# A change to a kernel

A Trainium2 kernel in Tile. Each change is traced through the code before it is run; then its result is given, and at the end why.

## The inputs

The reference program's inputs, by name, type and shape:

~~~text
x: float32 [4, 96, 64, 64]
L0_conv_ln_g: float32 [2, 96]
L0_conv_ln_b: float32 [2, 96]
L0_conv_in_w: float32 [2, 96, 384]
L0_conv_conv_w: float32 [2, 192, 4]
L0_conv_conv_b: float32 [2, 192]
L0_conv_xproj_w: float32 [2, 192, 38]
L0_conv_dt_w: float32 [2, 6, 192]
L0_conv_dt_b: float32 [2, 192]
L0_conv_A_log: float32 [2, 192, 16]
L0_conv_Dp: float32 [2, 192]
L0_conv_out_w: float32 [2, 192, 96]
L0_conv_gp_w: float32 [96, 96]
L0_conv_gp_b: float32 [96]
L0_conv_fus_w: float32 [96, 192]
L0_conv_fus_b: float32 [96]
L0_conv_bn_g: float32 [96]
L0_conv_bn_b: float32 [96]
L1_conv_norm_w: float32 [96]
L1_conv_in_proj_w: float32 [643, 96]
L1_conv_conv_w: float32 [448, 4]
L1_conv_conv_b: float32 [448]
L1_conv_dt_bias: float32 [3]
L1_conv_A_log: float32 [3]
L1_conv_D: float32 [3]
L1_conv_gnorm_w: float32 [192]
L1_conv_out_proj_w: float32 [96, 192]
L2_conv_ln_g: float32 [2, 96]
L2_conv_ln_b: float32 [2, 96]
L2_conv_in_w: float32 [2, 96, 384]
L2_conv_conv_w: float32 [2, 192, 4]
L2_conv_conv_b: float32 [2, 192]
L2_conv_xproj_w: float32 [2, 192, 38]
L2_conv_dt_w: float32 [2, 6, 192]
L2_conv_dt_b: float32 [2, 192]
L2_conv_A_log: float32 [2, 192, 16]
L2_conv_Dp: float32 [2, 192]
L2_conv_out_w: float32 [2, 192, 96]
L2_conv_gp_w: float32 [96, 96]
L2_conv_gp_b: float32 [96]
L2_conv_fus_w: float32 [96, 192]
L2_conv_fus_b: float32 [96]
L2_conv_bn_g: float32 [96]
L2_conv_bn_b: float32 [96]
L3_conv_conv_w: float32 [96, 1, 7, 7]
L3_conv_conv_b: float32 [96]
L3_conv_ln_g: float32 [96]
L3_conv_ln_b: float32 [96]
L3_conv_w1: float32 [96, 384]
L3_conv_b1: float32 [384]
L3_conv_w2: float32 [384, 96]
L3_conv_b2: float32 [96]
L3_conv_layer_scale: float32 [96, 1, 1]
~~~

## The kernel

This version passes the check below. Parts that the changes do not touch are left out, as marked.

~~~python
from contextlib import ExitStack
import numpy as np
import concourse.bass as bass
import concourse.tile as tile
from concourse import mybir
from concourse.bass import ds
from concourse.masks import make_identity
from concourse._compat import with_exitstack
F32 = mybir.dt.float32
AF = mybir.ActivationFunctionType
ALU = mybir.AluOpType
AX = mybir.AxisListType
PSUM = bass.MemoryType.PSUM
DRAM = bass.MemoryType.DRAM
B, C, HH, WW = 4, 96, 64, 64
L = HH * WW
P = 128
T = 512
NT = L // T
# ... lines 20 to 25 left out
HALFP = P // 2
HALVES = (slice(0, HALFP), slice(HALFP, P))
# ... lines 28 to 31 left out
NS = L // STEP
D0 = (0, 128, 64)
DI = 192
DST = 128
NH = 3
HD = 64
CONV = DI + 2 * DST
Q = 128
NQ = L // Q
BLK = 1024
QB = BLK // Q
# ... lines 43 to 45 left out
PE_ROWS = 4
HID = 4 * C
class Consts:
    def __init__(self, tc, pool):
# ... lines 50 to 52 left out
        self.ident = pool.tile([P, P], F32, name="ident")
        make_identity(nc, self.ident)
        self.center = pool.tile([C, C], F32, name="center")
        nc.vector.tensor_scalar(self.center, self.ident[:C, :C], -1.0 / C, None, ALU.add)
# ... lines 57 to 85 left out
def layernorm(nc, k, pools, src, dst, g, b, tag="ln"):
    work, psum = pools
# ... lines 88 to 90 left out
    nc.scalar.activation(sq, pc, AF.Square)
# ... lines 92 to 95 left out
    nc.vector.tensor_tensor(dst, pc, rs, ALU.mult)
    nc.gpsimd.tensor_scalar(dst, dst, g, b, ALU.mult, ALU.add)
def mamba_front(tc, k, x_in, pools, wt, parts, c, h, made):
    nc = tc.nc
    work, psum, dram = pools
# ... lines 101 to 104 left out
    def bank(name):
        return psum.tile([P, T], F32, tag="mm", name=name)
    centered, roots = [], []
    for n in range(2):
        xs = x_in[:, ds(n * T, T)]
        pc = bank("pc")[:C]
        nc.tensor.matmul(pc, lhsT=k.center, rhs=xs, start=True, stop=True)
        sq = work.tile([P, T], F32, tag="ua", name="sq", bufs=3)[:C]
        if parts is not None:
            nc.scalar.activation(sq, xs, AF.Copy, accum_out=parts[:, 2 * c + n : 2 * c + n + 1])
        nc.scalar.activation(sq, pc, AF.Square)
        centered.append((pc, sq))
        yield
    for n in range(2):
        pv = psum.tile([P, T], F32, tag="po", name="pv", bufs=1)[:C]
# ... lines 120 to 125 left out
    for n in range(2):
        nc.vector.tensor_tensor(into[n], centered[n][0], roots[n], ALU.mult)
# ... lines 128 to 134 left out
    for j in range(3):
        pu = bank("pu")
# ... lines 137 to 150 left out
    def gate(j):
        pz = bank("pz")
# ... lines 153 to 162 left out
    pd = bank("pd")
    for j in range(3):
        for i in range(2):
            half = ds(HALFP * i, HALFP)
            nc.tensor.matmul(
                pd[half], lhsT=wt["xproj"][half, j], rhs=x[half, j], start=(j == 0), stop=(j == 2),
# ... lines 169 to 172 left out
    rows = dram.tile([P, T], F32, name="rows")
    nc.sync.dma_start(rows, dbl)
# ... lines 175 to 178 left out
    def begin(j):
        pt = bank("pt")
        for i in range(2):
            half = ds(HALFP * i, HALFP)
            nc.tensor.matmul(
                pt[half], lhsT=wt["dt"][half, D0[j] : D0[j] + HALFP], rhs=dbl[half], start=True,
                stop=True,
            )
        pending.append(pt)
# ... lines 188 to 191 left out
    def sized(j):
        nc.gpsimd.tensor_tensor(du[:, j], deltas[j], x[:, j], ALU.mult)
# ... lines 194 to 206 left out
    for i in range(2):
        for q in range(2):
            r = HALFP * i + (QUART if q else RANK + 1)
            nc.sync.dma_start(
                bc[:, q, i], rows[r : r + NST, None].to_broadcast([NST, HEIGHT, T])
# ... lines 212 to 233 left out
class Scan:
# ... lines 235 to 237 left out
        self.work, self.state, self.psum = pools
# ... lines 239 to 249 left out
    def spread(self, g):
# ... lines 251 to 256 left out
        for i in range(GS):
            rows = ds(HALFP * i, HALFP)
            nc.tensor.matmul(
                g["bs"][:, i], lhsT=self.sel["du"][rows, g["half"], g["q"]],
                rhs=g["made"]["du"][rows, g["j"]], start=True, stop=True,
            )
        g["terms"] = g["da"], g["bs"]
    def product(self, g):
        if g["dma"]:
            self.tc.nc.gpsimd.tensor_tensor(g["du"], g["du"], self.b_or_c(g, 0), ALU.mult)
# ... lines 267 to 272 left out
    def scan(self, g):
# ... lines 274 to 276 left out
        if not g["dma"]:
            nc.vector.tensor_tensor(dbx, dbx, self.b_or_c(g, 0), ALU.mult)
# ... lines 279 to 282 left out
        nc.vector.tensor_tensor_scan(out, da, dbx, init, ALU.mult, ALU.add)
        g["hs"] = hs
    def after(self, g):
        nc, hs = self.tc.nc, g["hs"]
        g["hc"] = self.state.tile([P, GS, T], F32, name="hc", bufs=5)
        nc.gpsimd.tensor_tensor(g["hc"], hs, self.b_or_c(g, 1), ALU.mult)
# ... lines 289 to 291 left out
    def sums(self, g, other):
        nc = self.tc.nc
        q, j, made = g["q"], g["j"], g["made"]
        if q == 0:
            made["py"] = self.psum.tile([P, T], F32, tag="py", name="py", bufs=1)
        py = made["py"]
        for x in (other, g):
            for i in range(GS):
                nc.tensor.matmul(
                    py[ds(HALFP * i + QUART * x["half"], QUART)], lhsT=self.sel["sum"][:, q],
                    rhs=x["hc"][:, i], start=(q == 0), stop=(q == NQU - 1),
                )
    def skip(self, g):
        made, j = g["made"], g["j"]
        self.tc.nc.tensor.matmul(
            made["py"], lhsT=g["wt"]["d"][:, j], rhs=made["x"][:, j], start=False, stop=False
        )
    def close(self, g):
        j, made = g["j"], g["made"]
        if j == 0:
            made["y"] = self.work.tile([P, 3, T], F32, name="y", bufs=2)
        self.tc.nc.vector.tensor_tensor(made["y"][:, j], made["py"], made["z"][:, j], ALU.mult)
    def project(self, g, i, *parts):
        nc = self.tc.nc
        half = ds(HALFP * i, HALFP)
        for j in parts:
            if j is None:
                self.po = self.psum.tile([P, T], F32, tag="po", name="po", bufs=1)[:C]
                lhsT, rhs = g["wt"]["of_x"], self.tokens(g, i)
            else:
                lhsT, rhs = g["wt"]["out"][half, j], g["made"]["y"][half, j]
            nc.tensor.matmul(self.po, lhsT=lhsT, rhs=rhs, start=(j is None), stop=(j == 2))
    def keep(self, g, i):
        xs = self.tokens(g, i)
        if g["sub"] == 0:
            self.tc.nc.scalar.copy(xs, self.po)
        else:
            self.fuse(g, i, xs, self.po)
    def run(self, steps, wts, front, first, later):
        units = [(j, q, p) for j in range(3) for q in range(NQU) for p in range(2)]
        made = [first] + [{} for _ in steps[1:]]
        groups = [
            dict(
                b=b, sub=sub, c=c, wt=wts[sub], made=made[n], j=j, q=q, half=p, n=NQU * p + q,
                last=(q == NQU - 1 and p == 1), dma=(p == 1 and (q % 2 == 0 or (j, q) == (2, 1))),
            )
            for n, (b, sub, c) in enumerate(steps) for j, q, p in units
# ... lines 339 to 343 left out
        for n in range(-LEAD, total + 26):
# ... lines 345 to 347 left out
            def at(lag):
                return groups[n - lag] if 0 <= n - lag < total else None
# ... lines 350 to 376 left out
            if (g := at(3)) and g["half"]:
# ... lines 378 to 389 left out
def mamba_weights(nc, act, ident, wpool, w, sub, wt):
# ... lines 391 to 399 left out
    nc.vector.tensor_tensor(
        conv[:C], conv[:C], wt["in"][:, None, :DIN].to_broadcast([C, 4, DIN]), ALU.mult
# ... lines 402 to 405 left out
    for half in HALVES:
        nc.sync.dma_start(xp[half, :, :nb], w["xproj"][sub, :HALFP, :, :nb])
        nc.sync.dma_start(xp[half, :, QUART : QUART + NST], w["xproj"][sub, :HALFP, :, nb:])
# ... lines 409 to 414 left out
    for half in HALVES:
        nc.sync.dma_start(d[half, :, 0], w["d"][sub, :HALFP])
    yield
    wt["d"] = wpool.tile([P, 3, P], F32, name=f"w_dd{sub}")
    nc.vector.tensor_tensor(
        wt["d"], ident[:, None].to_broadcast([P, 3, P]), d.to_broadcast([P, 3, P]), ALU.mult
# ... lines 421 to 430 left out
    for half in HALVES:
        nc.sync.dma_start(wt["out"][half], w["out"][sub, :HALFP])
# ... lines 433 to 437 left out
def mamba_fusion(ctx: ExitStack, tc, k, src, dst, w):
    nc = tc.nc
    one = ctx.enter_context(tc.tile_pool(name="m1", bufs=1))
    chunks = []
    def fetch(parts=1):
# ... lines 443 to 445 left out
        chunks.append(one.tile([C, STEP], F32, name="X", bufs=5))
# ... lines 447 to 452 left out
    work = ctx.enter_context(tc.tile_pool(name="mwork", bufs=1))
    state = ctx.enter_context(tc.tile_pool(name="mstate", bufs=3))
    psum = ctx.enter_context(tc.tile_pool(name="mps", bufs=2, space=PSUM))
    dram = ctx.enter_context(tc.tile_pool(name="mdram", bufs=3, space=DRAM))
# ... lines 457 to 475 left out
    for q in range(NQU):
        pq = psum.tile([P, T], F32, tag="mm", name="pq")[:, :QUART]
        nc.tensor.transpose(pq, sel["du"][:QUART, 0, q], k.ident[:QUART, :QUART])
        nc.vector.tensor_copy(sel["sum"][:, q], pq)
    sums, means, squares = (one.tile([C, B * NT], F32, name=n) for n in ("sums", "means", "sqs"))
    def fuse(g, i, xs, po):
        n = g["b"] * NT + 2 * g["c"] + i
        b = g["b"]
        nc.scalar.activation(
            xs, po, AF.Identity, bias=gb[:, b : b + 1], accum_out=sums[:, n : n + 1]
# ... lines 486 to 488 left out
    def spread_out(g, i):
# ... lines 490 to 493 left out
        nc.scalar.activation(
            sq, xs, AF.Square, bias=means[:, n : n + 1], accum_out=squares[:, n : n + 1]
# ... lines 496 to 501 left out
    wts = [{"one": one7, "of_x": k.ident[:C, :C]}, {"one": one7}]
    for _ in mamba_weights(nc, k.act, k.ident, one, w, 0, wts[0]):
# ... lines 504 to 519 left out
    made = {}
    for _ in front(0, made):
        pass
    def other_weights():
        yield from mamba_weights(nc, k.act, k.ident, one, w, 1, wts[1])
# ... lines 525 to 528 left out
    def folded():
        wts[1]["of_x"] = fus[:, 0]
        for j in range(3):
            pt = psum.tile([P, T], F32, tag="po", name="pt", bufs=1)[:C, :P]
            nc.tensor.transpose(pt, wts[1]["out"][:, j], k.ident)
            turned = work.tile([P, T], F32, tag="ua", name="turned", bufs=3)[:C, :P]
            nc.scalar.copy(turned, pt)
            pw = psum.tile([P, T], F32, tag="po", name="pw", bufs=1)[:, :C]
            nc.tensor.matmul(pw, lhsT=turned, rhs=fus[:, 0], start=True, stop=True)
            nc.scalar.copy(wts[1]["out"][:, j], pw)
            yield
    def pooled_rows(b):
        at = slice(b, b + 1)
        nc.vector.reduce_sum(gsum[:, at], parts[:, b], axis=AX.X)
        yield
        pg = psum.tile([P, T], F32, tag="po", name="pg", bufs=1)[:C, :1]
        nc.tensor.matmul(pg, lhsT=gpw, rhs=gsum[:, at], start=True, stop=True)
        nc.scalar.activation(gp[:, at], pg, AF.Relu, bias=vec[:, 0:1], scale=1.0 / L)
        yield
        pg = psum.tile([P, T], F32, tag="po", name="pg", bufs=1)[:C, :1]
# ... lines 549 to 561 left out
    nc.vector.reduce_sum(mean, sums, axis=AX.X)
    nc.vector.tensor_scalar_mul(mean, mean, n / T)
    nc.vector.tensor_scalar_add(means, means, mean)
    nc.vector.tensor_tensor(means, means, means, ALU.mult)
    nc.vector.reduce_sum(between, means, axis=AX.X)
    nc.vector.reduce_sum(var, squares, axis=AX.X)
    nc.vector.scalar_tensor_tensor(var, between, float(T), var, ALU.mult, ALU.add)
# ... lines 569 to 571 left out
    nc.vector.tensor_tensor(sc, sc, vec[:, 2:3], ALU.mult)
    nc.vector.tensor_tensor(sh, mean, sc, ALU.mult)
# ... lines 574 to 584 left out
HALF_X = QB // 2
class Ssd:
    def __init__(self, ctx, tc, k, src, dst, w):
# ... lines 588 to 590 left out
        one = self.one = ctx.enter_context(tc.tile_pool(name="s1", bufs=1))
        self.work = ctx.enter_context(tc.tile_pool(name="swork", bufs=2))
        self.psum = ctx.enter_context(tc.tile_pool(name="sps", bufs=2, space=PSUM))
        self.dram = ctx.enter_context(tc.tile_pool(name="sdram", bufs=2, space=DRAM))
# ... lines 595 to 600 left out
        self.tri = one.tile([P, 2, Q], F32, name="tri")
        for r, step in enumerate((1, -1)):
            nc.gpsimd.affine_select(
                out=self.tri[:, r], in_=self.ones, compare_op=ALU.is_ge, fill=0.0, base=0,
                pattern=[[step, Q]], channel_multiplier=-step,
            )
        self.mask = one.tile([P, 2, 1, Q], F32, name="mask")
        nc.vector.tensor_scalar(
            self.mask[:, :, 0], self.tri, 1.0, 1e30, ALU.subtract, ALU.mult
        )
        self.xn = [one.tile([C + 1, L + 2 * PAD], F32, name=f"xn{o}") for o in range(2)]
        for x in self.xn:
            nc.vector.memset(x[:C, :PAD], 0.0)
            nc.vector.memset(x[:C, PAD + L :], 0.0)
            nc.gpsimd.memset(x[C : C + 1], 1.0)
        self.pk = None
        self.X = one.tile([C, L], F32, name="X")
# ... lines 618 to 622 left out
    def weights_of(self, w):
        nc, k, one = self.nc, self.k, self.one
        self.inw = one.tile([C + 1, 2 * DI + 2 * DST + NH], F32, name="inw")
        nc.sync.dma_start(self.inw, w["in"])
        conv = self.work.tile([P, 3 * BLK], F32, tag="pk", name="conv")
        conv = conv[:C, : 4 * DI].rearrange("c (k n) -> c k n", k=4)
        nc.sync.dma_start(conv, w["conv_wT"][:, :DI].partition_broadcast(C))
        yield
        xs = self.inw[:C, DI : 2 * DI]
        nc.vector.tensor_tensor(conv, conv, xs[:, None].to_broadcast([C, 4, DI]), ALU.mult)
        self.conv = one.tile([P, 3, DI], F32, name="sconv")
        for i, r0, r1, tap, c0 in PIECES:
            nc.sync.dma_start(self.conv[r0:r1, i], conv[c0 : c0 + r1 - r0, tap])
        self.xbias = one.tile([P, DI], F32, name="xbias")
        nc.sync.dma_start(self.xbias, w["in"][C, DI : 2 * DI].partition_broadcast(P))
        self.bcbias = one.tile([P, 2], F32, name="bcbias")
        nc.sync.dma_start(
            self.bcbias, w["in"][C, 2 * DI : 2 * DI + 2 * DST].rearrange("(q p) -> p q", q=2)
        )
        self.taps = one.tile([P, 2, 4], F32, name="taps")
        for q in range(2):
            of = w["conv_wT"][:, DI + q * DST : DI + (q + 1) * DST]
            nc.sync.dma_start(self.taps[:, q], of.rearrange("k p -> p k"))
        self.ad = one.tile([P, 2, NH], F32, name="ad")
        nc.sync.dma_start(self.ad, w["ad"].partition_broadcast(P))
        self.a = one.tile([P, 1, NH], F32, name="a")
# ... lines 649 to 666 stand in the diff
    def bank(self, tag):
        bufs = {"front": 3, "out": 1}.get(tag, 2)
        return self.psum.tile([P, T], F32, tag=tag, name=tag, bufs=bufs)
    def begin(self):
        nc, k = self.nc, self.k
        rest = self.xn[1][:C]
        for c in range(NT):
            nc.sync.dma_start(self.X[:, ds(c * T, T)], self.raw[0, :, ds(c * T, T)])
            nc.sync.dma_start(rest[:, ds(PAD + c * T, T)], self.res[0, :, ds(c * T, T)])
            if c == 1:
                yield
        self.batch = 0
        rows = self.dram.tile([NH, L], F32, name="dtrows")
        sq, pd = {}, {}
        for n in range(NT + 4):
            if 0 <= (c := n - 4):
                row = self.work.tile([C, T], F32, tag="nsq", name="dtrow")[:NH]
                nc.scalar.copy(row, pd.pop(c))
                nc.scalar.dma_start(rows[:, ds(c * T, T)], row)
            if n < NT:
                x = self.X[:, ds(n * T, T)]
                nc.scalar.activation(x, x, AF.Identity, bias=self.bn[1], scale=self.bn[0])
                nc.vector.tensor_tensor(x, x, rest[:, ds(PAD + n * T, T)], ALU.add)
                sq[n] = self.work.tile([C, T], F32, tag=("nx", "nr")[n % 2], name="sq")
                nc.scalar.activation(sq[n], x, AF.Square)
            if 0 <= (c := n - 1) < NT:
                pv = self.bank("front")[:C]
                nc.tensor.matmul(pv, lhsT=k.mean, rhs=sq[c], start=True, stop=True)
                rsqrt(k.act, sq[c], pv, self.eps)
            if 0 <= (c := n - 2) < NT:
                xn = self.xn[0][:C, ds(PAD + c * T, T)]
                nc.vector.scalar_tensor_tensor(
                    xn, self.X[:, ds(c * T, T)], self.norm, sq.pop(c), ALU.mult, ALU.mult
# ... lines 700 to 702 left out
        return rows
    def rmsnorm(self, b):
        nc, k = self.nc, self.k
        rows = self.dram.tile([NH, L], F32, name="dtrows")
# ... lines 707 to 714 left out
        def residual(n, g):
            nc.vector.tensor_tensor(g["x"], g["x"], g["res"], ALU.add)
        def squared(n, g):
            g["sq"] = self.work.tile([C, T], F32, name="nsq")
            nc.scalar.activation(g["sq"], g["x"], AF.Square)
            nc.scalar.dma_start(self.src[b, :, ds(n * T, T)], g["x"])
        def mean(n, g):
            g["pv"] = self.bank("front")[:C]
# ... lines 723 to 725 left out
        def scaled(n, g):
            xn = self.xn[0][:C, ds(PAD + n * T, T)]
            nc.vector.scalar_tensor_tensor(xn, g["x"], self.norm, g["sq"], ALU.mult, ALU.mult)
        def row(n, g):
            g["pd"] = self.step_rows(0, n)
        def stored(n, g):
            self.store_row(rows, n, g["pd"])
        stages = (load, None, affine, residual, squared, mean, root, scaled, row, stored)
        for m in range(4 * NT + len(stages)):
            for n, g in enumerate(items):
# ... lines 736 to 738 left out
        return rows
    def store_row(self, rows, c, pd):
        row = self.work.tile([C, T], F32, tag="nsq", name="dtrow")[:NH]
        self.nc.scalar.copy(row, pd)
        self.nc.scalar.dma_start(rows[:, ds(c * T, T)], row)
    def turn(self):
        high = T // WW
        xt = self.xn[1][:C, PAD : PAD + L].rearrange("c (w h) -> c h w", w=WW)
        for c in range(NT):
            xn = self.xn[0][:C, ds(PAD + c * T, T)]
            self.nc.gpsimd.tensor_copy(
                xt[:, c * high : (c + 1) * high], xn.rearrange("c (h w) -> c h w", w=WW)
# ... lines 751 to 753 left out
        rows = self.dram.tile([NH, L], F32, name="dtrows")
        for c in range(NT):
            pd = self.step_rows(1, c)
            yield
            self.store_row(rows, c, pd)
            yield
        return rows
    def step_rows(self, o, c):
        pd = self.bank("front")[:NH]
        self.nc.tensor.matmul(
            pd, lhsT=self.inw[:, DI + CONV :], rhs=self.xn[o][:, ds(PAD + c * T, T)],
# ... lines 765 to 767 left out
    def step_sizes(self, rows):
        nc, k = self.nc, self.k
        n = NQ * NH
        x, ua, lg = (
            self.work.tile([n, Q], F32, tag=m, name=m, bufs=1) for m in ("dtx", "ua", "row")
        )
        nc.sync.dma_start(x, rows.rearrange("h (c t) -> c h t", t=Q))
# ... lines 775 to 777 left out
        lo = self.work.tile([C, T], F32, tag="nsq", name="lo")[:n, :Q]
# ... lines 779 to 785 left out
        nc.gpsimd.tensor_tensor(x, x, lg, ALU.add)
        nc.gpsimd.tensor_tensor(x, x, lo, ALU.add)
        yield
        yield
        pt = self.bank("front")[:, :n]
        nc.tensor.transpose(pt, x, k.ident[:n, :n])
        yield
        self.dt = self.work.tile([P, n], F32, name="dt")
        nc.vector.tensor_copy(self.dt, pt)
        yield
    def decays(self, r):
        nc, k, dt = self.nc, self.k, self.dt
        n = NQ * NH
# ... lines 799 to 802 left out
        coef = self.work.tile([P, NQ, 3, NH], F32, name="coef")
        nc.vector.tensor_tensor(
            da.rearrange("p (c h) -> p c h", h=NH), dt.rearrange("p (c h) -> p c h", h=NH),
            self.a.to_broadcast([P, NQ, NH]), ALU.mult,
        )
        yield
        ps = self.bank("front")
# ... lines 810 to 818 left out
        pt = self.bank("front")[:n, :Q]
        nc.tensor.transpose(pt, dac, k.ident)
        yield
        row = self.work.tile([n, Q], F32, name="row", bufs=1)
        nc.vector.tensor_copy(row, pt)
        k.act.exp_ln(wt, wt, AF.Exp)
        yield
        rows = self.dram.tile([n, Q], F32, name="rows")
        nc.sync.dma_start(rows, row)
        nc.vector.tensor_scalar_mul(ndac, dac, -1.0)
        by_chunk = [m.rearrange("p (c h) -> p c h", h=NH) for m in (dt, wt)]
        nc.vector.tensor_copy(coef[:, :, 0], by_chunk[0])
        yield
        nc.vector.tensor_tensor(coef[:, :, 1], by_chunk[1], by_chunk[0], ALU.mult)
        nc.vector.tensor_copy(coef[:, :, 2], self.ad[:, 1:2].to_broadcast([P, NQ, NH]))
        return dict(ndac=ndac, dec=dec, edac=edac, coef=coef, rows=rows)
    def prelude(self, b, o, r):
        if r == 0:
            if (b, o) == (0, 0):
                rows = yield from self.begin()
                yield
            else:
                rows = yield from self.rmsnorm(b) if o == 0 else self.turn()
            self.ready.add((b, o))
            yield from self.step_sizes(rows)
        self.seq[b, o, r] = yield from self.decays(r)
    def stack(self, o, r, blk):
        pk = self.work.tile([P, 3 * BLK], F32, tag="pk", name="pk").rearrange(
            "p (i t) -> p i t", i=3
        )
        for i, r0, r1, tap, c0 in PIECES:
            x = self.xn[o][c0 : c0 + r1 - r0, ds(blk * BLK + (tap if r == 0 else 2 * PAD - tap), BLK)]
            self.nc.sync.dma_start(pk[r0:r1, i], x)
        return pk
    def front(self, b, o, r, blk, made, following):
        nc, k = self.nc, self.k
        xn = self.xn[o]
        base = blk * BLK
        plan = {}
        def at(age, what, *args):
            plan.setdefault(age, []).append((what, args))
        held = {}
        order = range(QB) if r == 0 else range(QB - 1, -1, -1)
        def start():
            made["x"], made["bc"] = [], []
            if r == 1:
                made["z"] = self.z[blk]
            held["pk"] = self.pk
            self.pk = None
        def channels(m):
            p = held["x", m] = self.bank("front")[:, :DI]
            for i in range(3):
                nc.tensor.matmul(
                    p, lhsT=held["pk"][:, i, ds(order[m] * Q, Q)], rhs=self.conv[:, i],
                    start=(i == 0), stop=(i == 2),
                )
        def biased(m):
            half, i = divmod(m, HALF_X)
            if i == 0:
                made["x"].append(self.work.tile([P, HALF_X, DI], F32, name=f"x{half}"))
            nc.vector.tensor_tensor(made["x"][half][:, i], held.pop(("x", m)), self.xbias, ALU.add)
        def project(i):
            q, (m0, m1) = i % 2, PARTS[i // 2]
            t0, n = min(order[m0], order[m1 - 1]) * Q, (m1 - m0) * Q
            p = self.bank("front")
            nc.tensor.matmul(
                p[:, : n + 3], lhsT=self.inw[:C, 2 * DI + q * DST : 2 * DI + (q + 1) * DST],
                rhs=xn[:C, ds(base + t0 + (0 if r == 0 else PAD), n + 3)], start=True, stop=True,
            )
            shifts = [p[:, ds(tap if r == 0 else 3 - tap, n)] for tap in range(4)]
            held["bc", i] = n, shifts
        def begin(i):
            q, (n, shifts) = i % 2, held["bc", i]
            if q == 0:
                made["bc"].append(self.work.tile([P, 2, n], F32, name=f"bc{i // 2}"))
            out = made["bc"][i // 2][:, q]
            held["bc", i] = out, shifts
            nc.vector.tensor_scalar(
                out, shifts[3], self.taps[:, q, 3:4], self.bcbias[:, q : q + 1], ALU.mult, ALU.add
            )
        def convolve(i, tap):
            q, (out, shifts) = i % 2, held["bc", i]
            nc.vector.scalar_tensor_tensor(
                out, shifts[tap], self.taps[:, q, tap : tap + 1], out, ALU.mult, ALU.add
# ... lines 903 to 909 stand in the diff
                    p[:, i * DI : (i + 1) * DI],
                    lhsT=xn[:C, ds(PAD + base + (c + i) * Q, Q)], rhs=self.inw[:C, :DI],
                    start=True, stop=True,
                )
        def gated(c):
            z = made["z"][:, c : c + 2]
            nc.scalar.copy(z.rearrange("p c n -> p (c n)"), held.pop(("z", c)))
        def silu(tiles):
            for n, t in enumerate(tiles):
                k.act.other(t, t, AF.Silu, back=(n == len(tiles) - 1))
        def silu_x():
            silu(made["x"] + [made["z"]] * (r == 0))
        def silu_bc():
            silu(made["bc"])
        def load():
            if following and following[:2] in self.ready:
                self.pk = self.stack(*following[1:])
        def turned(m):
            if m == 0:
                made["bt"] = self.work.tile([P, QB, DST], F32, name="bt")
            p = held["bt", m] = self.bank("front")
            for i in range(4):
                nc.tensor.transpose(
                    p[:, i * Q : (i + 1) * Q], self.part_of(made, r, m + i)[:, 0], k.ident
                )
        def kept(m):
            bt = made["bt"][:, m : m + 4]
            nc.scalar.copy(bt.rearrange("p c n -> p (c n)"), held.pop(("bt", m)))
        at(0, start)
        for m, age in enumerate(XAGES):
            at(age + 1, biased, m)
        for i, age in enumerate(BCAGES):
            at(age + 1, begin, i)
            for tap in range(3):
                at(age + 2 + tap, convolve, i, tap)
        if r == 0:
            for i, age in enumerate(ZAGES):
                at(age + 1, gated, 2 * i)
        for m, age in enumerate(XAGES):
            at(age, channels, m)
        for i, age in enumerate(BCAGES):
            at(age, project, i)
        if r == 0:
            for i, age in enumerate(ZAGES):
                at(age, gates, 2 * i)
        at(24, load)
        at(36, silu_x)
        at(46, silu_bc)
        for m in (0, 4):
            at(57 + m // 4, kept, m)
            at(56 + m // 4, turned, m)
        return plan
    @staticmethod
    def part_of(made, r, m):
        n, (m0, m1) = next((n, x) for n, x in enumerate(PARTS) if m < x[1])
        return made["bc"][n][:, :, ds((m - m0 if r == 0 else m1 - 1 - m) * Q, Q)]
    def sums_to(self, g):
        dr = self.work.tile([P, 2 * NH, Q], F32, name="dr", bufs=3)
        n = (g["blk"] * QB + g["c"] // 2 * 2) * NH
        self.nc.sync.dma_start(
            dr.rearrange("p n t -> p (n t)"),
            self.seq_of(g)["rows"][n : n + 2 * NH].rearrange("n t -> (n t)").partition_broadcast(P),
        )
        g["pair"]["dr"] = dr
# ... lines 974 to 980 stand in the diff
        )
    def decay(self, g):
        seg, n0 = g["seg"], (g["blk"] * QB + g["c"]) * NH
        ndac = self.seq_of(g)["ndac"]
        for h in range(NH):
            self.k.act.exp_ln(seg[:, h], seg[:, h], AF.Exp, bias=ndac[:, n0 + h : n0 + h + 1])
    def scores(self, g, halves):
        bm, cm = (self.part_of(g["made"], g["r"], g["m"])[:, q] for q in range(2))
        g["cb"] = halves[:, 0, :Q]
        self.nc.tensor.matmul(g["cb"], lhsT=bm, rhs=cm, start=True, stop=True)
    def weights(self, g):
        seg = g["seg"]
        self.nc.vector.tensor_tensor(
            seg, seg, g["cb"][:, None].to_broadcast([P, NH, Q]), ALU.mult
        )
    def inputs(self, g):
        c, made = g["c"], g["made"]
        xs = self.work.tile([P, 3, NH, HD], F32, name="xs", bufs=3)
        half, i = divmod(g["m"], HALF_X)
        x = made["x"][half][:, i].rearrange("p (k h d) -> p k h d", k=1, h=NH)
        coef = self.seq_of(g)["coef"][:, g["blk"] * QB + c, :, :, None]
        self.nc.gpsimd.tensor_tensor(
            xs, x.to_broadcast([P, 3, NH, HD]), coef.to_broadcast([P, 3, NH, HD]), ALU.mult
# ... lines 1004 to 1006 left out
    def heads(a):
        return a.rearrange("p (h d) -> p h d", h=NH)
    def by_head(self, g, m):
        n = (g["blk"] * QB + g["c"]) * NH
        return self.seq_of(g)[m][:, n : n + NH, None].to_broadcast([P, NH, HD])
    def state(self, g, halves):
        if g["last"]:
            return
        g["st"] = halves[:, 1, :DI]
# ... lines 1016 to 1018 left out
    def decayed(self, g, before):
        if g["last"]:
            return
        g["prev"] = self.work.tile([P, DI], F32, name="prev", bufs=3)
        if not g["first"]:
            self.nc.gpsimd.tensor_tensor(
                self.heads(g["prev"]), self.heads(before["prev"]), self.by_head(g, "dec"), ALU.mult
            )
    def update(self, g):
# ... lines 1028 to 1031 left out
        else:
            self.nc.vector.tensor_tensor(g["prev"], g["prev"], g["st"], ALU.add)
    def carried(self, g, before):
        g["py"] = self.bank("y")
        if not g["first"]:
            self.nc.tensor.matmul(
                g["py"][:, DI : 2 * DI], lhsT=self.part_of(g["made"], g["r"], g["m"])[:, 1],
                rhs=before["prev"], start=True, stop=True,
            )
    def within(self, g):
        for h in range(NH):
            ch = slice(HD * h, HD * h + HD)
            self.nc.tensor.matmul(
                g["py"][:, ch], lhsT=g["seg"][:, h], rhs=g["xs"][:, 0, ch], start=True, stop=True
            )
    def decayed_out(self, g):
        g["y"] = self.work.tile([P, DI], F32, name="y", bufs=3)
        if not g["first"]:
            self.nc.vector.tensor_tensor(
                self.heads(g["y"]), self.heads(g["py"][:, DI : 2 * DI]), self.by_head(g, "edac"),
                ALU.mult,
            )
    def skip(self, g):
        if not g["first"]:
            self.nc.gpsimd.tensor_tensor(g["y"], g["y"], g["xs"][:, 2], ALU.add)
# ... lines 1057 to 1070 stand in the diff
        k.act.exp_ln(ssq, ssq, AF.Ln, scale=1.0 / DI, bias=k.eps)
        k.act.exp_ln(ssq, ssq, AF.Exp, scale=-0.5)
# ... lines 1073 to 1107 stand in the diff
        parts = [ds(i * BLK, BLK) for i in range(L // BLK)]
        if self.batch is not None:
            for t in parts:
                self.nc.sync.dma_start(self.dst[self.batch, :, t], self.X[:, t])
        if b is not None:
            for t in parts:
                self.nc.sync.dma_start(self.X[:, t], self.src[b, :, t])
        self.batch = b
    def run(self):
        nc = self.nc
        nblk = L // BLK
        steps = [
            (b, o, r, blk if r == 0 else nblk - 1 - blk)
            for b in range(B) for o in range(2) for r in range(2) for blk in range(nblk)
        ]
        made = [{} for _ in steps]
        chunks = []
# ... lines 1125 to 1134 stand in the diff
        def advance(plan, age):
            for what, args in plan.pop(age, ()):
                what(*args)
        preludes = [
            (n, self.prelude(*steps[n][:3])) for n in range(0, len(steps), nblk)
        ]
        first = preludes.pop(0)[1]
        weights = self.weights_of(self.w)
        next(first)
        next(weights)
        next(first)
        next(weights)
        self.pk = self.stack(*steps[0][1:])
        plan = front(0)
        for age in range(60):
            advance(plan, age)
            if age % 2:
# ... lines 1152 to 1159 left out
        for n in range(-8, len(chunks) + 7):
            def at(lag):
                return chunks[n - lag] if 0 <= n - lag < len(chunks) else None
            began = len(traced)
            if (n + AHEAD) % QB == QB - 1 and self.pk is None and (
                m := (n + AHEAD + 1) // QB
            ) < len(steps):
                assert steps[m][:2] in self.ready
                self.pk = self.stack(*steps[m][1:])
            if (n + AHEAD) % QB == 0 and (m := (n + AHEAD) // QB) < len(steps):
                fronts.append((4 * n, front(m)))
            def prepare():
                if n >= 0 and preludes:
                    ahead = 5 if steps[preludes[0][0]][2] == 0 else 2
                    if n // QB >= preludes[0][0] - ahead:
                        if next(preludes[0][1], True):
                            preludes.pop(0)
            def fill(point):
                for start, plan in fronts:
                    advance(plan, 4 * n + point - start)
# ... lines 1180 to 1186 stand in the diff
            if g := at(1):
                self.gate(g)
            if g := at(-1):
                self.decayed(g, at(0))
            if g := at(-3):
                self.decay(g)
            fill(0)
            if g := at(0):
                self.within(g)
            if g := at(-1):
                self.weights(g)
            if g := at(-2):
                self.inputs(g)
            if (g := at(3)) and g["second"]:
                self.scaled(g)
            if g := at(1):
                self.square(g)
            fill(1)
            prepare()
            halves = self.bank("halves").rearrange("p (i n) -> p i n", i=2)
            if g := at(-1):
                self.state(g, halves)
            if g := at(-2):
                self.scores(g, halves)
            if g := at(0):
                self.decayed_out(g)
            if (g := at(2)) and g["second"]:
                self.scale(g)
# ... lines 1215 to 1229 stand in the diff
            for ins in traced[began:]:
                if ins.engine not in engines:
                    continue
                if ins.engine in last:
                    self.tc.add_manual_dep(ins, last[ins.engine].name, IN_ORDER, reason="order")
                last[ins.engine] = ins
        self.switch(None)
@with_exitstack
def ssd(ctx: ExitStack, tc, k, src, dst, w):
    Ssd(ctx, tc, k, src, dst, w).run()
@with_exitstack
def convnext(ctx: ExitStack, tc, k, src, out, w):
    raw, before, (bn_scale, bn_shift), src = src
    nc = tc.nc
    one = ctx.enter_context(tc.tile_pool(name="c1", bufs=1))
    work = ctx.enter_context(tc.tile_pool(name="cwork", bufs=2))
    psum = ctx.enter_context(tc.tile_pool(name="cps", bufs=2, space=PSUM))
    wide, strip, groups = WW + KS - 1, T // WW, C // QUART
# ... lines 1248 to 1253 left out
    def load(n):
        b, half = units[n]
        edges = (0, 8, 16, 24, 32, 35) if half == 0 else (29, 32, 40, 48, 56, 64)
        for y0, y1 in zip(edges, edges[1:]):
            size = (y1 - y0) * WW
            t = ds(y0 * WW, size)
# ... lines 1260 to 1264 left out
            row = y0 + HALF - high * half
            (nc.gpsimd if n else nc.vector).tensor_tensor(
                images[n % 4][:, row : row + y1 - y0, HALF : HALF + WW],
                x.rearrange("c (h w) -> c h w", w=WW), r.rearrange("c (h w) -> c h w", w=WW), ALU.add,
# ... lines 1269 to 1271 left out
    taps = one.tile([P, groups, PE_ROWS, 2], F32, name="taps")
    nc.vector.memset(taps, 0.0)
    kern = one.tile([P, groups, KS * KS], F32, name="kern")
    conv_b = one.tile([P, groups], F32, name="conv_b")
    for s in range(4):
        part = slice(QUART * s, QUART * (s + 1))
        nc.sync.dma_start(kern[part], w["conv"].rearrange("(g c) n -> c g n", g=groups))
        nc.sync.dma_start(conv_b[part], w["vecs"][:, 0].rearrange("(g c) -> c g", g=groups))
        for h in range(2 if s + 4 < KS else 1):
            nc.vector.tensor_copy(
                taps[part, :, :, h],
# ... lines 1283 to 1285 left out
    for s in range(4):
        part = slice(QUART * s, QUART * (s + 1))
        nc.vector.tensor_copy(quad[part, 0], k.ident[part, part])
    diag = one.tile([P, groups * PE_ROWS * 2, QUART], F32, name="diag")
    nc.vector.tensor_tensor(
        diag, quad.to_broadcast(diag.shape),
        taps.rearrange("p g y x -> p (g y x)")[:, :, None].to_broadcast(diag.shape), ALU.mult,
# ... lines 1293 to 1321 left out
    nc.vector.tensor_tensor(shift, b2, scale, ALU.mult)
# ... lines 1323 to 1327 left out
    nc.vector.tensor_tensor(wt["b1"], wt["b1"], pb, ALU.add)
    nc.vector.tensor_scalar_mul(wt["w1"], wt["w1"], ln_g)
    def first_taps(i):
# ... lines 1331 to 1333 left out
        for m in range(2 * PE_ROWS):
            for s in range(4):
                at = (s * strip + m // 2) * wide + 4 * (m % 2)
                x = stacks[i][0][:, ds(at, strip * wide)].rearrange("p (h w) -> p h w", w=wide)
                nc.tensor.matmul(
                    p[QUART * s : QUART * (s + 1)], lhsT=diag[:, g, m], rhs=x[:, :, :WW],
# ... lines 1340 to 1345 left out
    def other_taps(i):
        n, g = items[i]
        acc = accs[i].rearrange("p (h w) -> p h w", w=WW)
        for tap in range(PE_ROWS * KS, KS * KS):
            y, x = tap // KS - PE_ROWS, tap % KS
            nc.vector.scalar_tensor_tensor(
                acc, stacks[i][1][:, y : y + strip, x : x + WW], kern[:, g, tap : tap + 1], acc,
                ALU.mult, ALU.add,
# ... lines 1354 to 1356 left out
        if g == 0:
            turned.append(work.tile([C, 4, T], F32, name="turned"))
        for s in range(4):
            nc.sync.dma_start(
                turned[n][QUART * g : QUART * (g + 1), s], accs[i][QUART * s : QUART * (s + 1)]
            )
    def bank(tag, bufs):
        return psum.tile([P, T], F32, tag=tag, name=tag, bufs=bufs)
    def center(n, s):
        pc = bank("ln", 2)[:C]
        nc.tensor.matmul(pc, lhsT=k.center, rhs=turned[n][:, s], start=True, stop=True)
        sq = work.tile([C, T], F32, name="sq")
        nc.scalar.activation(sq, pc, AF.Square)
        return pc, sq
    def variance(sq):
        pv = bank("ln", 2)[:C]
# ... lines 1373 to 1376 left out
    def normed(pc, rs):
        hn = work.tile([C, T], F32, name="hn")
        nc.vector.tensor_tensor(hn, pc, rs, ALU.mult)
        return hn
    def mlp(n):
        b, half = units[n]
# ... lines 1383 to 1391 left out
        for s in range(4):
            for last, at in stored:
                nc.sync.dma_start(out[b, :, at], last)
            t, x = ds((4 * half + s) * T, T), hn
            g = work.tile([P, HID // P, T], F32, name="g")
            for j in range(HID // P):
                p = bank("hid", 3)
# ... lines 1399 to 1409 left out
            po = bank("out", 1)[:C]
            for j in range(HID // P):
                nc.tensor.matmul(
                    po, lhsT=wt["w2"][:, j], rhs=g[:, j], start=(j == 0), stop=(j == HID // P - 1)
# ... lines 1414 to 1416 left out
                if j == HID // P - 1:
                    y = work.tile([C, T], F32, name="y", bufs=3)
                    nc.scalar.activation(y, po, AF.Identity, bias=shift, scale=scale)
                    rows = y.rearrange("c (h w) -> c h w", w=WW)
                    at = HALF + s * strip
                    nc.gpsimd.tensor_tensor(
                        rows, rows, images[n % 4][:, at : at + strip, HALF : HALF + WW], ALU.add
# ... lines 1424 to 1426 left out
        for last, at in stored:
            nc.sync.dma_start(out[b, :, at], last)
    accs, turned = [], []
# ... lines 1430 to 1433 left out
    for i, (n, g) in enumerate(items):
# ... lines 1435 to 1458 left out
def program(ctx: ExitStack, tc, ins, out):
    nc = tc.nc
    const = ctx.enter_context(tc.tile_pool(name="const", bufs=1))
    dram = ctx.enter_context(tc.tile_pool(name="xdram", bufs=1, space=DRAM))
    k = Consts(tc, const)
    w = [{n[3:]: a for n, a in ins.items() if n.startswith(f"L{i}_")} for i in range(4)]
    x = [ins["x"]] + [dram.tile([B, C, L], F32, name=f"x{i}") for i in range(1, 4)] + [out]
    for i, block in ((0, ssd), (2, convnext)):
        raw = dram.tile([B, C, L], F32, name=f"raw{i}")
        norm = mamba_fusion(tc, k, x[i], raw, w[i])
        block(tc, k, (raw, x[i], norm, x[i + 1]), x[i + 2], w[i + 1])
def _pack(x):
    def tiles(a):
        rows = [a[:, :128], np.concatenate([a[:, 128:], a[:, :64]], axis=1), a[:, 64:]]
        return np.stack(rows, axis=2)
    out = {"x": x["x"].reshape(B, C, L)}
# ... lines 1475 to 1494 left out
    last = np.concatenate([np.zeros(DI, g["conv_b"].dtype), g["conv_b"], g["dt_bias"]])
# ... lines 1496 to 1518 left out
def kernel(**inputs):
# ... lines 1520 to 1527 left out
    out = nc.dram_tensor("out", (B, C, L), F32, kind="ExternalOutput").ap()
# ... lines 1529 to 1531 left out
    return r.results[0]["out"].reshape(B, C, HH, WW)
~~~

## The check

Each version is built for the chip and then run in the instruction-level simulator with its race detector on. The run must end, and the outputs must be finite and agree with the reference within bounds. A version can fail by a data race, a semaphore race, a deadlock, NaN or inf, wrong values, a read of memory that it has not written, or a refusal by the build. The simulator fills memory that was never written with NaN and refuses most reads of bytes that still belong to an earlier tile. Tile gives a tile its slot at its first write; tiles of one tag take their slots in the order in which the code first writes them, while other ready work may be reordered; a deadlock over slots is found when the kernel is built.

## Change 1, to the kernel above

~~~diff
--- before.py
+++ after.py
@@ -649,18 +649,14 @@
         k.act.exp_ln(self.a[:, 0], self.ad[:, 0], AF.Exp)
         nc.vector.tensor_scalar_mul(self.a, self.a, -1.0)
         yield
-        self.opw = one.tile([P, 4, C], F32, name="opw")
-        gn = one.tile([P, 4], F32, name="gn")
-        nc.vector.memset(self.opw, 0.0)
-        nc.vector.memset(gn, 0.0)
-        low, up = slice(0, HD), slice(HD, P)
-        for j, rows, n, of in (
-            (0, slice(0, P), slice(0, P), 0), (1, low, low, 1), (2, up, low, 0), (3, low, up, 0),
-            (3, up, up, 2),
-        ):
-            nc.sync.dma_start(self.opw[rows, j], w["out"][n, of])
-            nc.sync.dma_start(gn[rows, j : j + 1], w["gnorm"][n, of : of + 1])
-        for j in range(4):
+        self.opw = one.tile([P, NH, C], F32, name="opw")
+        gn = one.tile([P, NH], F32, name="gn")
+        for h in range(NH):
+            n = slice(h % 2 * HD, (h % 2 + 1) * HD)
+            for rows in HALVES:
+                nc.sync.dma_start(self.opw[rows, h], w["out"][n, h // 2])
+                nc.sync.dma_start(gn[rows, h : h + 1], w["gnorm"][n, h // 2 : h // 2 + 1])
+        for j in range(NH):
             nc.vector.tensor_scalar(
                 self.opw[:, j], self.opw[:, j], gn[:, j : j + 1], 0.25, ALU.mult, ALU.mult
             )
@@ -903,7 +899,7 @@
             )
         def gates(c):
             if c == 0:
-                made["z"] = self.z[blk] = self.work.tile([P, QB, DI], F32, name="z", bufs=L // BLK + 1)
+                made["z"] = self.z[blk] = self.work.tile([P, QB, DI], F32, name="z", bufs=L // BLK)
             p = held["z", c] = self.bank("front")[:, : 2 * DI]
             for i in range(2):
                 nc.tensor.matmul(
@@ -974,7 +970,7 @@
     def seq_of(self, g):
         return self.seq[g["b"], g["o"], g["r"]]
     def mask_of(self, g):
-        seg = g["seg"] = self.work.tile([P, NH, Q], F32, name="seg", bufs=6)
+        seg = g["seg"] = self.work.tile([P, NH, Q], F32, name="seg", bufs=7)
         self.nc.gpsimd.tensor_tensor(
             seg, g["pair"]["dr"][:, ds(g["c"] % 2 * NH, NH)],
             self.mask[:, g["r"]].to_broadcast([P, NH, Q]), ALU.add,
@@ -1057,14 +1053,18 @@
     def gate(self, g):
         nc, pair, c = self.nc, g["pair"], g["c"]
         if "yz" not in pair:
-            pair["yz"] = self.work.tile([P, 2, DI], F32, name="yz", bufs=3)
+            pair["yz"] = self.work.tile([P, NH, 2, HD], F32, name="yz", bufs=3)
             pair["ssq"] = self.work.tile([P, 2], F32, name="ssq", bufs=3)
         py = g["py"][:, :DI]
         nc.vector.tensor_tensor(py, g["xs"][:, 2] if g["first"] else g["y"], py, ALU.add)
-        nc.vector.tensor_tensor(pair["yz"][:, c % 2], py, g["made"]["z"][:, c], ALU.mult)
+        nc.vector.tensor_tensor(
+            pair["yz"][:, :, c % 2], self.heads(py), self.heads(g["made"]["z"][:, c]), ALU.mult
+        )
     def square(self, g):
         yz, ssq, i = g["pair"]["yz"], g["pair"]["ssq"], g["c"] % 2
-        self.nc.scalar.activation(g["y"], yz[:, i], AF.Square, accum_out=ssq[:, i : i + 1])
+        self.nc.scalar.activation(
+            self.heads(g["y"]), yz[:, :, i], AF.Square, accum_out=ssq[:, i : i + 1]
+        )
     def scale(self, g):
         nc, k = self.nc, self.k
         yz, ssq = g["pair"]["yz"], g["pair"]["ssq"]
@@ -1073,35 +1073,44 @@
     def scaled(self, g):
         yz, ssq = g["pair"]["yz"], g["pair"]["ssq"]
         for n in range(2):
-            self.nc.gpsimd.tensor_scalar(yz[:, n], yz[:, n], ssq[:, n : n + 1], None, ALU.mult)
+            self.nc.gpsimd.tensor_scalar(
+                yz[:, :, n], yz[:, :, n], ssq[:, n : n + 1], None, ALU.mult
+            )
     def by_channels(self, g):
         yz = g["pair"]["yz"]
         pt = g["pair"]["pt"] = self.bank("out")
-        for n in range(3):
-            tok = yz.rearrange("p i n -> p (i n)")[:, n * P : (n + 1) * P]
-            self.nc.tensor.transpose(pt[:, n * Q : (n + 1) * Q], tok, self.k.ident)
+        for h in range(NH):
+            self.nc.tensor.transpose(
+                pt[:, h * Q : (h + 1) * Q], yz[:, h].rearrange("p i n -> p (i n)"), self.k.ident
+            )
     def turned(self, g):
-        yt = g["pair"]["yt"] = self.work.tile([P, 3, Q], F32, name="yt")
-        self.nc.vector.tensor_copy(yt.rearrange("p i n -> p (i n)"), g["pair"]["pt"][:, : 3 * Q])
+        four = g["four"]
+        if "yt" not in four:
+            four["yt"] = self.work.tile([P, NH, 2, Q], F32, name="yt")
+        self.nc.vector.tensor_copy(
+            four["yt"][:, :, g["c"] // 2 % 2],
+            g["pair"]["pt"][:, : NH * Q].rearrange("p (h n) -> p h n", h=NH),
+        )
     def project(self, g):
-        yt = g["pair"]["yt"]
-        po = g["pair"]["po"] = self.bank("out")[:C, : 2 * Q]
-        for n in range(2):
-            for m in range(2):
+        yt = g["four"]["yt"]
+        po = g["four"]["po"] = self.bank("out")[:C]
+        by_chunk = po.rearrange("c (k i n) -> c k i n", k=2, i=2)
+        for h in range(NH):
+            for i, half in enumerate(HALVES):
                 self.nc.tensor.matmul(
-                    po[:, n * Q : (n + 1) * Q], lhsT=self.opw[:, (0, 1, 3, 2)[2 * n + m]],
-                    rhs=yt[:, (0, 1, 2, 1)[2 * n + m]], start=(m == 0), stop=(m == 1),
+                    by_chunk[:, :, i], lhsT=self.opw[half, h], rhs=yt[half, h], start=(h == 0),
+                    stop=(h == NH - 1),
                 )
     def finish(self, g):
-        b, o, blk, i, po = g["b"], g["o"], g["blk"], g["c"] // 2, g["pair"]["po"]
+        b, o, blk, i, po = g["b"], g["o"], g["blk"], g["c"] // 4, g["four"]["po"]
         if b != self.batch:
             self.switch(b)
-        t0 = blk * BLK + 2 * i * Q
+        t0 = blk * BLK + 4 * i * Q
         X = self.X
         if o == 0:
-            x = X[:, ds(t0, 2 * Q)]
+            x = X[:, ds(t0, 4 * Q)]
         else:
-            x = X.rearrange("c (h w) -> c w h", w=WW)[:, ds(t0 // HH, 2 * Q // HH)]
+            x = X.rearrange("c (h w) -> c w h", w=WW)[:, ds(t0 // HH, 4 * Q // HH)]
             po = po.rearrange("c (w h) -> c w h", h=HH)
         self.nc.vector.tensor_tensor(x, x, po, ALU.add)
     def switch(self, b):
@@ -1125,10 +1134,11 @@
         for n, (b, o, r, blk) in enumerate(steps):
             for m in range(QB):
                 pair = {} if m % 2 == 0 else pair
+                four = {} if m % 4 == 0 else four
                 chunks.append(dict(
-                    b=b, o=o, r=r, blk=blk, m=m, c=m if r == 0 else QB - 1 - m, made=made[n], pair=pair,
+                    b=b, o=o, r=r, blk=blk, m=m, c=m if r == 0 else QB - 1 - m, made=made[n], pair=pair, four=four,
                     first=(m == 0 and n % nblk == 0), last=(m == QB - 1 and n % nblk == nblk - 1),
-                    second=(m % 2 == 1),
+                    second=(m % 2 == 1), fourth=(m % 4 == 3),
                 ))
         def front(n):
             return self.front(*steps[n], made[n], steps[n + 1] if n + 1 < len(steps) else None)
@@ -1180,7 +1190,7 @@
             prepare()
             if g := at(0):
                 self.carried(g, at(1))
-            if (g := at(6)) and g["second"]:
+            if (g := at(6)) and g["fourth"]:
                 self.finish(g)
             if (g := at(5)) and g["second"]:
                 self.turned(g)
@@ -1215,15 +1225,15 @@
             fill(2)
             if (g := at(4)) and g["second"]:
                 self.by_channels(g)
-            if (g := at(5)) and g["second"]:
+            if (g := at(5)) and g["fourth"]:
                 self.project(g)
             if g := at(-1):
                 self.update(g)
             if g := at(0):
                 self.skip(g)
-            if g := at(-4):
+            if g := at(-5):
                 self.mask_of(g)
-            if (g := at(-6)) and not g["second"]:
+            if (g := at(-7)) and not g["second"]:
                 self.sums_to(g)
             fill(3)
             fronts = [f for f in fronts if f[1]]
~~~

### Trace

1. The diff, hunk by hunk.
- `weights_of`: `opw` becomes `[P, 3, C]`, `gn` becomes `[P, 3]`; both memsets go; each head's rows are loaded into both `HALVES`.
- `gates`: tag `z` goes from 5 to 4 slots.
- `mask_of`: tag `seg` goes from 6 to 7 slots.
- `gate`, `square`, `scaled`: `yz` becomes `[P, 3, 2, 64]`, addressed as `[:, :, i]`.
- `by_channels`: one transpose per head into the `out` bank.
- `turned`: `yt` becomes `[P, 3, 2, 128]`, shared by four chunks.
- `project`: `po` is a whole `out` bank `[96, 512]`; six matmuls with 64-row operands from `HALVES`.
- `finish`: 512 tokens at a time.
- `run`: dict `four`, flag `fourth`; `finish` and `project` run on `fourth`; `mask_of` moves to lag -5, `sums_to` to lag -7.

2. Weights. Is any byte of `opw` or `gn` unwritten without the memsets? For h = 0, 1, 2 both halves (0:64, 64:128) are loaded, so all 128 partitions of all three columns are written. The sources are h=0: rows 0:64 of piece 0; h=1: rows 64:128 of piece 0; h=2: rows 0:64 of piece 1. The old code used `(0, all, 0)` and `(low, low, 1)` for the same channels. Closed. The removed memsets carried write-after-write waits on those tiles, and in the old code they also zeroed the halves of columns 1 and 2 that no load filled.

3. `yz` layout. `gate` writes `yz[:, :, c % 2]`, shape `[P, 3, 64]`, matching `heads(py)`. A pair holds c = (0,1) for r=0 and c = (7,6) for r=1, so both values of i are written before `scaled` and `by_channels` read them. The bytes stay at 384 floats. `gate` still has one PSUM input. `square` sums 192 values into `ssq[:, i]`. `yz[:, h]` flattens to 128 contiguous columns, so the transpose puts chunk parity i on partitions 64i to 64i+63.

4. `yt`. For r=0, pairs end at c=1 and c=3, so `c // 2 % 2` gives 0 then 1. For r=1, pairs end at c=6 and c=4, giving 1 then 0, and then c=2 and c=0 give 1 then 0. At trip n=8 chunk 3 is `at(5)`; `turned` precedes `project` in that trip, so both slabs are written. In `finish`, c = 3, 7, 4, 0 give i = 0, 1, 1, 0, and t0 = base + 512i. Column k·256 + i·128 + n is chunk 2k+i of the four, which is token order.

5. Tag `out`, one slot. Trip 5 holds `by_channels` (chunk 1), trip 6 `turned`, trip 7 `by_channels` (chunk 3), trip 8 `turned` then `project`, and trip 9 `finish` at the top and `by_channels` (chunk 5) later. Each tile's last reader is traced before the next tile's first write, so there is no cycle here.

6. `project`, matmul by matmul. `po` is 512 fp32 columns, one 2 KiB bank, partitions 0 to 95. `by_chunk[:, :, 0]` addresses columns 0:128 and 256:384; `by_chunk[:, :, 1]` addresses 128:256 and 384:512.
- (h=0, i=0), `start=True`, operands at partitions 0:64.
- (h=0, i=1), `start=True`, operands at partitions 64:128.
- (h=1, i=0), `start=False`; (h=1, i=1), `start=False`.
- (h=2, i=0), (h=2, i=1), `start=False`, `stop=True`.

7. Do two row tiles write one bank? `lhsT=self.opw[half, h], rhs=yt[half, h]` start at partition 0 for i=0 and at partition 64 for i=1, each 64 rows. The Trainium skill, "TensorE: Matmul & The Clock Gate", says the row position of a tile follows the operands' start partition, and that matmuls in distinct row groups run concurrently, starting a few nanoseconds apart. So consecutive matmuls here are different row tiles. Both write partitions 0 to 95 of the same bank, quadrants 0 to 2. The Trainium skill, "PSUM — Partial Sum Buffer", says different row tiles may not access one bank together, that software must synchronise them, and that such writes into one bank and quadrant raise the collision error; disjoint columns do not help. The two outputs are disjoint regions of one tile, and both writers are TensorE matmuls, so Tile gives them only queue order. The `IN_ORDER` edges give issue order; in-order start and end do not prevent overlap. No line between the two matmuls separates them. The other half-operand matmuls differ: `pd[half]` and `pt[half]` write different quadrants, and the mamba `project` uses one `half` per `po`. This is a bank conflict at trip n=8, in the first `project` call.

8. Do the written-bits survive? The same PSUM page says a start matmul clears the bits for the whole bank over the quadrants written, and that two open groups in one bank and quadrant cannot both start. Matmul 2 clears the bits matmul 1 set on columns 0:128 and 256:384. Matmul 3 finds them clear and overwrites, so head 0 is lost for even chunks. Odd chunks keep their bits and sum all three heads. The old code closed group n=0 before starting n=1. On a chip, wrong finite values would follow at matmul 3, one instruction after the conflict of step 7.

9. `z` with 4 slots. With r=0, blocks 0 to 3 take four tiles, which r=1 reads in order 3, 2, 1, 0. The fifth tile belongs to step 8 (chunks 64 on) and needs a free slot at its first write, `gated`, shortly before trip 64. Block 3's tile is last read by `gate` of chunk 39, at trip 40, and block 2's at trip 48. Tile gives the slot at the first write, from the free pool, so a slot is free by then. `AHEAD` and `ZAGES` are left out; only a front starting more than 24 trips early would block. No cycle shows in the printed lines.

10. `seg` and `dr`. `seg` of chunk m is written at trip m-5, late, and last read by `within` at trip m, earlier in the trip, so about six are live against 7 slots. `dr` of a pair starting at m is written at trip m-7 and read at m-5 and m-4, so at most two or three are live against 3 slots. The loop starts at -8, so chunk 0's `sums_to` at trip -7 is reached.

11. Is `self.seq` filled one trip earlier? For r=1 the prelude starts 2 blocks ahead: for chunk 32, trip 16, with two `prepare()` calls a trip until `sums_to` at trip 25, about 20 advances against a handful of yields in `decays`. For r=0, 33 trips give about 66 advances; `rmsnorm` has about 42 rounds plus the yields that follow. Some yields are left out, and no shortfall shows.

12. Space. `z` frees 6144 bytes, `seg` adds 1536, `yt` adds 2 × 1536, `opw` shrinks by 384. The net is a decrease. PSUM tags are unchanged.

13. Forecast. Two faults sit in `project`, both in every call. The conflict between row tiles arises at the second matmul, (h=0, i=1), with nothing but queue order behind the first. The lost head 0 arises at the third matmul. The race detector should therefore stop the run first on the PSUM bank conflict. A builder refusal is less likely.

Verdict before the run: it fails with a data race (chance of passing: 3 in 100).

### Result

The version failed with a data race.

~~~text
PsumBankConflict: PSUM bank conflict (core 0): PE WRITE(out_17442) and the earlier PE WRITE(out_17442) both use PSUM bank 7, partitions 0-31, and nothing orders them: the earlier instruction is PE instruction #4677 and engine PE is only synchronized with PE instructions through #4664. PSUM collision: two Tensor Engine matmuls from different row tiles (stationary operands at SBUF partitions 0 and 64, tiling mode 64x128) write the same PSUM bank quadrant (partitions 0-95 and 0-95) without ordering. The PE array runs different row tiles of one tiling mode concurrently; on trn2 this is NRT error 1004 (PSUM_COLLISION) at 4 or more fp32 columns per matmul and silently wrong sums at 1-2 columns.
Prior Instruction I-17443 :  PE Matmult out=[dt.float32@out_17442_set:[[512, 96], [256, 2], [1, 128]]] in=[dt.float32@yt_17301_set:[[768, 64], [1, 256]], dt.float32@opw_16913_set:[[288, 64], [1, 96]]] start_tensor_calc=True stop_tensor_calc=False tile_size=(64, 128) tile_position=(0, 0) 
Current Instruction I-17444 :  PE Matmult wait:S[DMAHW5_49]>=5008 out=[dt.float32@out_17442_set+128:[[512, 96], [256, 2], [1, 128]]] in=[dt.float32@yt_17301_set+49152:[[768, 64], [1, 256]], dt.float32@opw_16913_set+18432:[[288, 64], [1, 96]]] start_tensor_calc=True stop_tensor_calc=False tile_size=(64, 128) tile_position=(64, 0) 
~~~

## Trying a fix

Step 7 found it: I-17443 and I-17444 are its pair (h=0, i=0) and (h=0, i=1), at tile positions (0, 0) and (64, 0), both writing `po`, here out_17442 in bank 7. The repair tried here gives all six matmuls one row tile; it must also close step 8's overlapping groups.

~~~diff
--- before.py
+++ after.py
@@ -650,14 +650,15 @@
         nc.vector.tensor_scalar_mul(self.a, self.a, -1.0)
         yield
-        self.opw = one.tile([P, NH, C], F32, name="opw")
+        self.opw = one.tile([P, 2, NH, C], F32, name="opw")
+        nc.vector.memset(self.opw, 0.0)
         gn = one.tile([P, NH], F32, name="gn")
         for h in range(NH):
             n = slice(h % 2 * HD, (h % 2 + 1) * HD)
-            for rows in HALVES:
-                nc.sync.dma_start(self.opw[rows, h], w["out"][n, h // 2])
+            for i, rows in enumerate(HALVES):
+                nc.sync.dma_start(self.opw[rows, i, h], w["out"][n, h // 2])
                 nc.sync.dma_start(gn[rows, h : h + 1], w["gnorm"][n, h // 2 : h // 2 + 1])
         for j in range(NH):
             nc.vector.tensor_scalar(
-                self.opw[:, j], self.opw[:, j], gn[:, j : j + 1], 0.25, ALU.mult, ALU.mult
+                self.opw[:, :, j], self.opw[:, :, j], gn[:, j : j + 1], 0.25, ALU.mult, ALU.mult
             )
     def bank(self, tag):
@@ -1096,8 +1097,8 @@
         po = g["four"]["po"] = self.bank("out")[:C]
         by_chunk = po.rearrange("c (k i n) -> c k i n", k=2, i=2)
-        for h in range(NH):
-            for i, half in enumerate(HALVES):
+        for i in range(2):
+            for h in range(NH):
                 self.nc.tensor.matmul(
-                    by_chunk[:, :, i], lhsT=self.opw[half, h], rhs=yt[half, h], start=(h == 0),
+                    by_chunk[:, :, i], lhsT=self.opw[:, i, h], rhs=yt[:, h], start=(h == 0),
                     stop=(h == NH - 1),
                 )
~~~

Every operand now spans 128 partitions, so no two row tiles meet in the bank, and the zero rows of `opw` drop the other chunk. With `i` outermost the first group is complete before the second clears the written-bits, so head 0 survives. `opw` grows to 2304 bytes per partition, well inside what `z` freed; both slabs of `yt` are written, so zeros meet finite values. The remaining risk is a fault that the first conflict hid in the changed lags or slots. Chance of passing: 90 in 100.

The patched version passed the check.

The run confirms that full-height operands with `i` outermost let `project` pass; it does not separate the two parts of that cure, and the patched version was not run on a chip. The fault is cured, with no wait added between the matmuls; the loads into `opw` again wait for its memset. One row tile for all six matmuls was not the only repair: a wait between the row tiles, or a PSUM bank for each, also meets the rule. Given up are the 64-row operands, so the two row groups no longer overlap, and a memset is back. The lags, the slot counts and the 512-token `po` stay. No printed line elsewhere needs the same mend.

## Why change 1 failed

The rule is in the Trainium skill, "PSUM — Partial Sum Buffer": different row tiles of one tiling mode must not write one bank and quadrant unsynchronised, whatever the columns. Before the change, 128-row operands from `self.opw[:, ...]` and `yt[:, ...]` gave every matmul one row position, and group n=0 stopped before n=1 started. Each matmul of the failing version writes 256 columns, above the 4 at which the message gives error 1004, so a chip would report it too.

The trace in hindsight. Step 7 decided it, and step 13 placed it rightly at the second matmul. Its list of the other half-operand matmuls leaves out those of `spread`, which write `g["bs"][:, i]`; the allocation of `bs` is not printed. Step 10's "about six" for `seg` is one too many: `within` at trip m precedes `mask_of` in the trip, so five are live in the traced order.

Step 11 counts one trip too few for r=0: five blocks ahead of chunk 64, trips 24 to 57 are 34 trips and give 68 advances. Steps 9 and 11 rested on left-out `AHEAD`, `ZAGES` and yields. The failing version was already built and run, which settles the `z` and `out` slots and the filling of `self.seq`. The patched version keeps those changes and passed, so they hid no second failure. Step 8's lost head was never run alone, because the patch closed it together with the conflict. Step 12's total shifts: the padded `opw` is 768 bytes per partition above the original instead of 384 below, and the sum is still a decrease.

To carry over. When a change slices matmul operands to start at different partitions, such as 0 and 64, check whether matmuls from different row tiles, with no wait between them, write the same PSUM bank and quadrant, since disjoint columns and queue order do not separate row tiles. Check also that no group's `start` there falls inside another group that is still open.
